# A change to a kernel

A Trainium2 kernel in raw Bass. Each change is traced through the code before it is run; then its result is given, and at the end why.

## The inputs

From the reference program:

~~~python
kernel_name = 'mk_dlrm_tower_d1_rec_r8_0af57e'
~~~

The reference program's inputs, by name, type and shape:

~~~text
r_bottom_mlp_out: float32 [2048, 128]
ids: int32 [2048, 27]
tbl_0: float32 [1000, 128]
tbl_1: float32 [12500, 128]
tbl_2: float32 [1250, 128]
tbl_3: float32 [125000, 128]
tbl_4: float32 [1000, 128]
tbl_5: float32 [12500, 128]
tbl_6: float32 [1250, 128]
tbl_7: float32 [1250, 128]
tbl_8: float32 [1000, 128]
tbl_9: float32 [12500, 128]
tbl_10: float32 [12500, 128]
tbl_11: float32 [12500, 128]
tbl_12: float32 [1000, 128]
tbl_13: float32 [1250, 128]
tbl_14: float32 [1000, 128]
tbl_15: float32 [1000, 128]
tbl_16: float32 [12500, 128]
tbl_17: float32 [12500, 128]
tbl_18: float32 [1250, 128]
tbl_19: float32 [12500, 128]
tbl_20: float32 [1250, 128]
tbl_21: float32 [1250, 128]
tbl_22: float32 [1250, 128]
tbl_23: float32 [1000, 128]
tbl_24: float32 [1250, 128]
tbl_25: float32 [1250, 128]
tbl_26: float32 [1000, 128]
W_top1: float32 [607, 512]
b_top1: float32 [512]
W_top2: float32 [512, 256]
b_top2: float32 [256]
W_top3: float32 [256, 1]
~~~

## The kernel

This version passes the check below.

~~~python
import concourse.bass as bass
from concourse import mybir
from contextlib import ExitStack
B = 2048
F = 27
D = 128
VOCAB = [1000, 12500, 1250, 125000, 1000, 12500, 1250, 1250, 1000, 12500, 12500, 12500, 1000, 1250,
         1000, 1000, 12500, 12500, 1250, 12500, 1250, 1250, 1250, 1000, 1250, 1250, 1000]
N1, N2 = 512, 256
PAIRS = F * (F - 1) // 2
ROWS = 125
SMALLEST = [f for f in range(F) if VOCAB[f] == 8 * ROWS]
NEXT = [f for f in range(F) if VOCAB[f] == 10 * ROWS]
HOT_TABLES = SMALLEST[:4] + NEXT[:1] + SMALLEST[4:6] + NEXT[1:2] + SMALLEST[6:]
HOT = len(HOT_TABLES)
GATHERED_TABLES = [f for f in range(F) if f not in HOT_TABLES]
GATHERED = len(GATHERED_TABLES)
ORDER = HOT_TABLES + GATHERED_TABLES
CHUNKS = [VOCAB[f] // ROWS for f in HOT_TABLES]
HALF = 128
HALVES = B // HALF
TILE = 2 * HALF
WINDOW = 4
WIDE = WINDOW * HALF
OWN = [[(0, 1)], [(2, 3), (4,)], [(5, 6), (7,)], [(8, 9)]]
PARTS = 2
MASKS = 5
SLOTS = 2
STAGES = 3
PAD = 32
PACK = 2
GRAM_ROWS = (PACK - 1) * PAD + F - 1
COLUMNS = 64
STRIPS = 128 // COLUMNS
STRIP = 16
SET = STRIPS * STRIP
SETS = HALF // SET
X_CHUNKS = 3
WEIGHT_LOADS = 6 + X_CHUNKS
SPLIT = 112
Y_COLUMNS = 32
Y_STRIPS = 128 // Y_COLUMNS
def spread(count, most):
    n = -(-count // most)
    sizes = [count // n + (i < count % n) for i in range(n)]
    return [(sum(sizes[:i]), size) for i, size in enumerate(sizes)]
GROUPS = spread(GATHERED, 4)
NG = len(GROUPS)
RING = 2 * NG
BLOCKS = [(F - X_CHUNKS - 3 * r, F - 1 - 3 * r) for r in range(-(-(F - 1) // X_CHUNKS))]
BLOCK_ROW = [sum(n for _, n in BLOCKS[:r]) for r in range(len(BLOCKS))]
X_ROWS = [sum(n for i, n in BLOCKS if i + c > 0) for c in range(X_CHUNKS)]
assert max(X_ROWS) <= 128
LAST = HALVES - 1
TILES = HALVES // 2
UNITS = TILES + 1
BANKS = 3
def used(n, b):
    return (n - b + BANKS - 1) // BANKS
LOOKUPS = [(ks, 0, m + 1) for m in range(WINDOW) for ks in OWN[m]]
FRONT = len(LOOKUPS)
AFTER = []
for h in range(LAST):
    AFTER.append([len(LOOKUPS) + i for i in range(len(OWN[h % WINDOW]))])
    LOOKUPS += [(ks, h + 1, min(WINDOW, LAST - h)) for ks in OWN[h % WINDOW]]
ENTRIES = [CHUNKS[ks[0]] * len(ks) // 2 for ks, _, _ in LOOKUPS]
def entries_to(n):
    return sum(ENTRIES[:n])
def owner(entry):
    return max(n for n in range(len(LOOKUPS)) if entries_to(n) <= entry)
def lookup_fills(n):
    return [("lookup", n, k) for k in LOOKUPS[n][0]]
FRONT_ORDER = [("lookup", 0), ("lookup", 1), ("lookup", 2), ("transpose", 0, 0), ("transpose", 0, 1), ("lookup", 3),
               ("transpose", 0, 2), ("lookup", 4), ("transpose", 0, 3), ("transpose", 0, 4), ("lookup", 5)]
assert FRONT == 6 and NG == 5
FILLS = []
for what in FRONT_ORDER:
    FILLS += lookup_fills(what[1]) if what[0] == "lookup" else [what]
FRONT_FILLS = len(FILLS)
for h in range(HALVES):
    if h > 0:
        FILLS += [("transpose", h, g) for g in range(NG)]
    if h < LAST:
        for n in AFTER[h]:
            FILLS += lookup_fills(n)
NUMBER = {what: n for n, what in enumerate(FILLS)}
def transpose_fill(h, g):
    return NUMBER["transpose", h, g]
def lookup_fill(n, k):
    return NUMBER["lookup", n, k]
def on_scalar(fill):
    what, _, which = FILLS[fill]
    return fill < FRONT_FILLS or what == "lookup" or which % 2 == 1
def unit_columns(u):
    if u < TILES - 1:
        return u % 2, 0, TILE
    return (TILES - 1) % 2, (u - TILES + 1) * HALF, HALF
def build(nc, tables, idx_d, hot_ids_d, bottom_d, w1_d, wa_d, wb_d, b1_d, w2_d, b2_d, w3_d, ident_d, rowid_d, out_d):
    fp32, i32 = mybir.dt.float32, mybir.dt.int32
    f32r = mybir.dt.float32r
    ALU = mybir.AluOpType
    ACT = mybir.ActivationFunctionType
    ctx = ExitStack()
    with ctx:
        def sb(name, shape, dt):
            return ctx.enter_context(nc.sbuf_tensor(name, shape, dt))
        def ps(name, shape):
            return ctx.enter_context(nc.psum_tensor(name, shape, fp32))
        def sem(name):
            return ctx.enter_context(nc.semaphore(name))
        idx = sb("idx", [128, HALVES, GATHERED], i32)
        rows = sb("rows", [128, 2, GATHERED * D], fp32)
        eT = sb("eT", [128, HALF, PAD], fp32)
        eH = sb("eH", [128, HOT, WIDE], fp32)
        pairs = sb("pairs", [128, (F - 1) * HALF], fp32)
        x = sb("x", [128, 2, 2, X_CHUNKS * HALF], fp32)
        bottom = sb("bottom", [128, 2, TILE], fp32)
        parts = [sb(f"parts{k}", [128, PARTS, CHUNKS[k] * D], f32r) for k in range(HOT)]
        mask = sb("mask", [128, MASKS, 2 * WIDE], f32r)
        hot_i = sb("hot_i", [128, SLOTS, 2 * WIDE], i32)
        rowid = sb("rowid", [128, 8 + 10], fp32)
        ident = sb("ident", [128, 128], fp32)
        w1 = sb("w1", [128, X_CHUNKS + 1, N1], fp32)
        w2 = sb("w2", [128, N1 // 128, N2], fp32)
        w3 = sb("w3", [128, N2 // 128, Y_COLUMNS], fp32)
        b1 = sb("b1", [128, N1 // 128], fp32)
        b2 = sb("b2", [128, N2 // 128], fp32)
        h1 = sb("h1", [128, N1 // 128, TILE], fp32)
        wb = h1[:, 0:N1 // TILE, :].rearrange("p m s -> p (m s)")
        h2 = sb("h2", [128, N2 // 128, TILE], fp32)
        y = sb("y", [128, TILE // Y_STRIPS], fp32)
        col_bank = [ps(f"col_bank{b}", [128, 512]) for b in range(BANKS)]
        gram_bank = [ps(f"gram_bank{b}", [128, STRIP // PACK, 32 * PACK]) for b in range(BANKS)]
        mlp_bank = [ps(f"mlp_bank{b}", [128, 2, TILE]) for b in range(2)]
        idx_loaded = sem("idx_loaded")
        gathered = [sem(f"gathered{s}") for s in range(RING)]
        rowid_loaded = sem("rowid_loaded")
        ident_loaded = sem("ident_loaded")
        weights_loaded = sem("weights_loaded")
        w1_summed = sem("w1_summed")
        pads_cleared = sem("pads_cleared")
        table_loaded = [sem(f"table_loaded{s}") for s in range(STAGES)]
        high_made = sem("high_made")
        low_made = sem("low_made")
        hot_ids_loaded = [sem(f"hot_ids_loaded{s}") for s in range(SLOTS)]
        masks_made = sem("masks_made")
        masks_used = sem("masks_used")
        col_full = [sem(f"col_full{b}") for b in range(BANKS)]
        col_copied = [sem(f"col_copied{b}") for b in range(BANKS)]
        hot_copied = sem("hot_copied")
        gram_full = [sem(f"gram_full{b}") for b in range(BANKS)]
        gram_copied = [sem(f"gram_copied{b}") for b in range(BANKS)]
        x_loaded = [sem(f"x_loaded{p}") for p in range(2)]
        last_x_loaded = sem("last_x_loaded")
        bottom_loaded = [sem(f"bottom_loaded{p}") for p in range(2)]
        l1_full = sem("l1_full")
        h1_made = sem("h1_made")
        l2_full = sem("l2_full")
        h2_made = sem("h2_made")
        l3_full = sem("l3_full")
        y_made = sem("y_made")
        y_stored = sem("y_stored")
        def rows_of(h, g):
            first, size = GROUPS[g]
            return rows[:, h % 2, first * D:(first + size) * D]
        def stage_of(k):
            at = (0, 8 * D, 18 * D)[k % STAGES]
            return pairs[:, at:at + CHUNKS[k] * D]
        def row_of(k, c):
            at = c if CHUNKS[k] == 8 else 8 + c
            return rowid[0:ROWS, at:at + 1]
        def gathered_count(h, g):
            n = h * NG + g
            return 16 * sum(GROUPS[k % NG][1] for k in range(n % RING, n + 1, RING))
        def transposed(h, g):
            n = transpose_fill(h, g)
            return eT[:, :, HOT + GROUPS[g][0]:HOT + GROUPS[g][0] + GROUPS[g][1]], \
                col_bank[n % BANKS][:, 0:GROUPS[g][1] * HALF].rearrange("p (f s) -> p s f", s=HALF)
        def looked_up(n, k):
            _, _, wide = LOOKUPS[n]
            first = (WINDOW - wide) * HALF if n < FRONT else 0
            return eH[:, k, first:first + wide * HALF], col_bank[lookup_fill(n, k) % BANKS][:, 0:wide * HALF]
        def pairs_of(s, t, j):
            a = s * SET + t * STRIP
            return pairs[0:F - 1, :].rearrange("p (g s) -> p g s", s=HALF)[:, :, a + j:a + STRIP:PACK]
        def gram_of(b, t, j):
            row = COLUMNS * t + PAD * j
            return gram_bank[b][row:row + F - 1, :, j * (F - 1):(j + 1) * (F - 1)].rearrange("p q g -> p g q")
        def x_block(h, r):
            (i, n), row = BLOCKS[r], BLOCK_ROW[r]
            c = max(0, 1 - i)
            return x[row:row + n, h // 2 % 2, h % 2, c * HALF:X_CHUNKS * HALF], \
                pairs[0:n, (i + c - 1) * HALF:(i + X_CHUNKS - 1) * HALF]
        def layer1_out(u, m):
            if u == TILES:
                return (*col_bank, gram_bank[1].rearrange("p q g -> p (q g)"))[m][:, 0:HALF]
            _, at, size = unit_columns(u)
            return mlp_bank[m // 2][:, m % 2, at:at + size]
        def layer2_out(u, m):
            if u == TILES:
                return gram_bank[2].rearrange("p q g -> p (q g)")[:, m * HALF:(m + 1) * HALF]
            _, at, size = unit_columns(u)
            return mlp_bank[0][:, m, at:at + size]
        def layer3_out(u):
            _, _, size = unit_columns(u)
            if u == TILES:
                return gram_bank[0].rearrange("p q g -> p (q g)")[:, 0:size // Y_STRIPS]
            return mlp_bank[1][:, 0, 0:size // Y_STRIPS]
        block = ctx.enter_context(nc.Block())
        @block.gpsimd
        def _(pool):
            pool.wait_ge(idx_loaded, 16)
            for h in range(HALVES):
                for g, (first, size) in enumerate(GROUPS):
                    before = h * NG + g - RING
                    if before >= 0:
                        n = transpose_fill(before // NG, before % NG)
                        pool.wait_ge(col_full[n % BANKS], n // BANKS + 1)
                    for i in range(size):
                        f = first + i
                        pool.indirect_dma_start(
                            out=rows_of(h, g)[:, i * D:(i + 1) * D], out_offset=None, in_=tables[GATHERED_TABLES[f]],
                            in_offset=bass.IndirectOffsetOnAxis(ap=idx[:, h, f:f + 1], axis=0),
                        ).then_inc(gathered[(h * NG + g) % RING], 16)
            for b in range(BANKS):
                pool.wait_ge(gram_copied[b], STRIPS * used(HALVES * SETS, b))
            for r in range(2, len(BLOCKS), 3):
                out, src = x_block(LAST, r)
                pool.dma_start(out, src).then_inc(last_x_loaded, 16)
        @block.sync
        def _(sp):
            def load_table(k):
                src = tables[HOT_TABLES[k]].rearrange("(p c) d -> p (c d)", c=CHUNKS[k])
                for a, b in ((0, SPLIT), (SPLIT, ROWS)):
                    sp.dma_start(stage_of(k)[a:b, :], src[a:b, :]).then_inc(table_loaded[k % STAGES], 16)
            def load_hot_ids(n):
                ks, _, wide = LOOKUPS[n]
                size = len(ks) * wide * HALF
                if n >= SLOTS:
                    sp.wait_ge(masks_made, entries_to(n - SLOTS + 1))
                src = hot_ids_d[n:n + 1, 0:size]
                sp.dma_start(hot_i[:, n % SLOTS, 0:size], src.broadcast_to([128, size])).then_inc(hot_ids_loaded[n % SLOTS], 16)
            def load_bottom(t):
                if t >= 2:
                    sp.wait_ge(l1_full, 2 * (t - 1))
                sp.dma_start(bottom[:, t % 2, :], bottom_d[:, t * TILE:(t + 1) * TILE]).then_inc(bottom_loaded[t % 2], 16)
            def load_x(h, blocks):
                for b in range(BANKS):
                    sp.wait_ge(gram_copied[b], STRIPS * used((h + 1) * SETS, b))
                for r in blocks:
                    out, src = x_block(h, r)
                    sp.dma_start(out, src).then_inc(x_loaded[h % 2], 16)
            def store_y(t):
                sp.wait_ge(y_made, UNITS if t == TILES - 1 else t + 1)
                parts_of_y = 2 if t == TILES - 1 else 1
                out = out_d[:, t * TILE:(t + 1) * TILE].rearrange("a (h c s) -> c (a h) s", h=parts_of_y, c=Y_STRIPS)
                src = y[0:128:Y_COLUMNS, :].rearrange("c (h s) -> c h s", h=parts_of_y)
                sp.dma_start(out, src).then_inc(y_stored, 16)
            sp.dma_start(idx[:, :, :].rearrange("p h f -> p (h f)"), idx_d).then_inc(idx_loaded, 16)
            load_table(0)
            load_hot_ids(0)
            sp.dma_start(rowid[:, :], rowid_d).then_inc(rowid_loaded, 16)
            load_table(1)
            load_table(2)
            load_hot_ids(1)
            sp.dma_start(ident[:, :], ident_d).then_inc(ident_loaded, 16)
            for k in range(STAGES, HOT):
                sp.wait_ge(low_made, k - STAGES + 1)
                load_table(k)
                if k in (4, 6, 8, 9):
                    load_hot_ids((k + 1) // 2)
            load_hot_ids(FRONT)
            sp.dma_start(w1[:, X_CHUNKS, :], wa_d).then_inc(weights_loaded, 16)
            sp.dma_start(wb, wb_d).then_inc(weights_loaded, 16)
            for c in range(X_CHUNKS):
                sp.dma_start(w1[0:X_ROWS[c], c, :], w1_d[0:X_ROWS[c], c * N1:(c + 1) * N1]).then_inc(weights_loaded, 16)
            sp.dma_start(w2[:, :, :], w2_d.rearrange("(c p) n -> p c n", p=128)).then_inc(weights_loaded, 16)
            sp.dma_start(w3[:, :, :].rearrange("p c m -> p (c m)"), w3_d).then_inc(weights_loaded, 16)
            sp.dma_start(b1[:, :], b1_d).then_inc(weights_loaded, 16)
            sp.dma_start(b2[:, :], b2_d).then_inc(weights_loaded, 16)
            for n in range(FRONT + 1, AFTER[1][0] + 1):
                load_hot_ids(n)
            for h in range(HALVES):
                if h % 2 == 0:
                    load_bottom(h // 2)
                    if h >= 4:
                        store_y(h // 2 - 2)
                load_x(h, range(0, len(BLOCKS), 3) if h == LAST else range(len(BLOCKS)))
                if h + 1 < LAST:
                    for n in AFTER[h + 1][1:] + (AFTER[h + 2][:1] if h + 2 < LAST else []):
                        load_hot_ids(n)
            store_y(TILES - 2)
            store_y(TILES - 1)
            sp.wait_ge(y_stored, 16 * TILES)
        @block.scalar
        def _(act):
            def make_high(k):
                act.wait_ge(table_loaded[k % STAGES], 32 * (k // STAGES) + 32)
                nc.scalar.activation(parts[k][0:ROWS, 0, :], stage_of(k)[0:ROWS, :], ACT.Copy).then_inc(high_made, 1)
            def copy_lookup(n):
                for k in LOOKUPS[n][0]:
                    fill = lookup_fill(n, k)
                    if on_scalar(fill):
                        act.wait_ge(col_full[fill % BANKS], fill // BANKS + 1)
                        out, src = looked_up(n, k)
                        nc.scalar.activation(out, src, ACT.Copy).then_inc(col_copied[fill % BANKS], 1)
            def copy_transposed(h, g):
                fill = transpose_fill(h, g)
                if on_scalar(fill):
                    act.wait_ge(col_full[fill % BANKS], fill // BANKS + 1)
                    out, src = transposed(h, g)
                    nc.scalar.activation(out, src, ACT.Copy).then_inc(col_copied[fill % BANKS], 1)
            def place_hot(h, m):
                at, first, last = (h - m - 1) % WINDOW * HALF, OWN[m][0][0], OWN[m][-1][-1] + 1
                return nc.scalar.activation(eT[:, :, first:last].rearrange("p s f -> p f s"),
                                            eH[:, first:last, at:at + HALF], ACT.Copy)
            def place_early(h):
                for b in range(BANKS):
                    act.wait_ge(gram_full[b], used(h * SETS, b))
                for m in range(WINDOW):
                    if m != (h - 1) % WINDOW:
                        place_hot(h, m)
            def place_late(h):
                for n in AFTER[h - 1]:
                    for k in LOOKUPS[n][0]:
                        fill = lookup_fill(n, k)
                        act.wait_ge(col_copied[fill % BANKS], fill // BANKS + 1)
                place_hot(h, (h - 1) % WINDOW).then_inc(hot_copied, 1)
            def copy_pairs(h):
                if h > 0:
                    act.wait_ge(x_loaded[(h - 1) % 2], 16 * len(BLOCKS) * ((h - 1) // 2 + 1))
                else:
                    act.wait_ge(low_made, HOT)
                for s in range(SETS):
                    n = h * SETS + s
                    act.wait_ge(gram_full[n % BANKS], n // BANKS + 1)
                    for j in range(PACK):
                        last = nc.scalar.activation(pairs_of(s, 1, j), gram_of(n % BANKS, 1, j), ACT.Copy)
                    last.then_inc(gram_copied[n % BANKS], 1)
            def relu1(u, b):
                _, at, size = unit_columns(u)
                act.wait_ge(l1_full, 2 * u + b + 1)
                if u == 0 and b == 0:
                    act.wait_ge(w1_summed, 1)
                for m in range(2 * b, 2 * b + 2):
                    last = nc.scalar.activation(h1[:, m, at:at + size], layer1_out(u, m), ACT.Relu, bias=b1[:, m:m + 1])
                last.then_inc(h1_made, 1)
            def relu2(u):
                _, at, size = unit_columns(u)
                act.wait_ge(l2_full, u + 1)
                for m in range(2):
                    last = nc.scalar.activation(h2[:, m, at:at + size], layer2_out(u, m), ACT.Relu, bias=b2[:, m:m + 1])
                last.then_inc(h2_made, 1)
            def copy_y(u):
                _, at, size = unit_columns(u)
                act.wait_ge(l3_full, u + 1)
                if u > 0:
                    act.wait_ge(y_stored, 16 * min(u, TILES - 1))
                nc.scalar.activation(y[:, at // Y_STRIPS:(at + size) // Y_STRIPS], layer3_out(u), ACT.Copy).then_inc(y_made, 1)
            for k in (0, 1, 2):
                make_high(k)
            copy_lookup(0)
            for k in (3, 4):
                make_high(k)
            copy_lookup(1)
            make_high(5)
            copy_lookup(2)
            copy_transposed(0, 0)
            copy_transposed(0, 1)
            for k in (6, 7):
                make_high(k)
            copy_lookup(3)
            copy_transposed(0, 2)
            make_high(8)
            copy_lookup(4)
            make_high(9)
            copy_transposed(0, 3)
            copy_transposed(0, 4)
            for m in range(WINDOW):
                for n in [n for n in range(FRONT) if LOOKUPS[n][0] in OWN[m]]:
                    if n == FRONT - 1:
                        copy_lookup(n)
                    for k in LOOKUPS[n][0]:
                        fill = lookup_fill(n, k)
                        act.wait_ge(col_copied[fill % BANKS], fill // BANKS + 1)
                last = place_hot(0, m)
            last.then_inc(hot_copied, 1)
            act.wait_ge(weights_loaded, 16 * WEIGHT_LOADS)
            copy_pairs(0)
            place_early(1)
            for n in AFTER[0]:
                copy_lookup(n)
            place_late(1)
            for h in range(1, HALVES):
                for g in range(NG):
                    copy_transposed(h, g)
                if h % 2 == 0 and h >= 4:
                    copy_y(h // 2 - 2)
                copy_pairs(h)
                if h % 2 == 0:
                    relu1(h // 2 - 1, 0)
                elif h >= 3:
                    relu2(h // 2 - 1)
                if h < LAST:
                    place_early(h + 1)
                    for n in AFTER[h]:
                        copy_lookup(n)
                    place_late(h + 1)
                if h % 2 == 0:
                    relu1(h // 2 - 1, 1)
            for b in range(BANKS):
                act.wait_ge(gram_copied[b], STRIPS * used(HALVES * SETS, b))
            for r in range(1, len(BLOCKS), 3):
                out, src = x_block(LAST, r)
                nc.scalar.dma_start(out, src).then_inc(x_loaded[LAST % 2], 16)
            copy_y(TILES - 2)
            relu1(TILES - 1, 0)
            relu1(TILES - 1, 1)
            relu2(TILES - 1)
            for m in range(N1 // 128):
                act.wait_ge(l1_full, 2 * TILES + m + 1)
                nc.scalar.activation(h1[:, m, HALF:TILE], layer1_out(TILES, m), ACT.Relu, bias=b1[:, m:m + 1])\
                    .then_inc(h1_made, 1)
            relu2(TILES)
            for u in range(TILES - 1, UNITS):
                copy_y(u)
        @block.vector
        def _(dve):
            nc.vector.memset(eT[:, :, F:PAD], 0.0).then_inc(pads_cleared, 1)
            def make_masks(n, part=slice(None)):
                ks, _, wide = LOOKUPS[n]
                size = wide * HALF
                dve.wait_ge(hot_ids_loaded[n % SLOTS], 16 * (n // SLOTS) + 16)
                for c in range(ENTRIES[n])[part]:
                    entry = entries_to(n) + c
                    if entry >= MASKS:
                        old = owner(entry - MASKS)
                        at = entry - MASKS - entries_to(old)
                        if at < ENTRIES[old] - 1:
                            dve.wait_ge(masks_used, entries_to(old) - old + at + 1)
                        else:
                            fill = lookup_fill(old, LOOKUPS[old][0][-1])
                            dve.wait_ge(col_full[fill % BANKS], fill // BANKS + 1)
                    ids = hot_i[0:ROWS, n % SLOTS, 0:len(ks) * size]
                    if len(ks) == 2:
                        last = nc.vector.tensor_scalar(mask[0:ROWS, entry % MASKS, 0:2 * size], ids, row_of(ks[0], c), None,
                                                       ALU.is_equal)
                    else:
                        for i in range(2):
                            last = nc.vector.tensor_scalar(mask[0:ROWS, entry % MASKS, i * size:(i + 1) * size], ids,
                                                           row_of(ks[0], 2 * c + i), None, ALU.is_equal)
                    last.then_inc(masks_made, 1)
                    dve.drain()
            def copy_lookup(n):
                for k in LOOKUPS[n][0]:
                    fill = lookup_fill(n, k)
                    if not on_scalar(fill):
                        dve.wait_ge(col_full[fill % BANKS], fill // BANKS + 1)
                        dve.wait_ge(hot_copied, LOOKUPS[n][1])
                        out, src = looked_up(n, k)
                        nc.vector.tensor_copy(out, src).then_inc(col_copied[fill % BANKS], 1)
            def copy_transposed(h, g):
                fill = transpose_fill(h, g)
                if not on_scalar(fill):
                    dve.wait_ge(col_full[fill % BANKS], fill // BANKS + 1)
                    out, src = transposed(h, g)
                    nc.vector.tensor_copy(out, src).then_inc(col_copied[fill % BANKS], 1)
            def copy_pairs(h):
                if h > 0:
                    dve.wait_ge(x_loaded[(h - 1) % 2], 16 * len(BLOCKS) * ((h - 1) // 2 + 1))
                for s in range(SETS):
                    n = h * SETS + s
                    dve.wait_ge(gram_full[n % BANKS], n // BANKS + 1)
                    for j in range(PACK):
                        last = nc.vector.tensor_copy(pairs_of(s, 0, j), gram_of(n % BANKS, 0, j))
                    last.then_inc(gram_copied[n % BANKS], 1)
            dve.wait_ge(rowid_loaded, 16)
            def make_low(k):
                dve.wait_ge(high_made, k + 1)
                nc.vector.tensor_tensor(parts[k][0:ROWS, 1, :], stage_of(k)[0:ROWS, :],
                                        parts[k][0:ROWS, 0, :].bitcast(fp32), ALU.subtract).then_inc(low_made, 1)
            for n in range(FRONT):
                for k in LOOKUPS[n][0]:
                    make_low(k)
                make_masks(n)
            def make_entries(first, end):
                for n in range(FRONT, len(LOOKUPS)):
                    a, b = max(first, entries_to(n)), min(end, entries_to(n + 1))
                    if a < b:
                        make_masks(n, slice(a - entries_to(n), b - entries_to(n)))
            def masks_behind_gram(h):
                n = AFTER[h][0]
                pair_used = entries_to(n + 1) + MASKS
                make_entries(entries_to(n) + MASKS, pair_used)
                copy_lookup(n)
                for single in AFTER[h][1:]:
                    make_entries(pair_used, entries_to(single + 1) + MASKS)
                    copy_lookup(single)
            make_entries(entries_to(FRONT), entries_to(FRONT) + MASKS)
            copy_pairs(0)
            masks_behind_gram(0)
            dve.wait_ge(weights_loaded, 16 * WEIGHT_LOADS)
            nc.vector.tensor_tensor(w1[:, X_CHUNKS, :], w1[:, X_CHUNKS, :], wb, ALU.add).then_inc(w1_summed, 1)
            for h in range(1, HALVES):
                for g in range(NG):
                    copy_transposed(h, g)
                copy_pairs(h)
                if h < LAST:
                    masks_behind_gram(h)
        @block.tensor
        def _(pe):
            def fill_free(fill):
                if fill >= BANKS:
                    pe.wait_ge(col_copied[fill % BANKS], fill // BANKS)
            def look_up(n):
                ks, _, wide = LOOKUPS[n]
                size, chunks = wide * HALF, CHUNKS[ks[0]]
                for k in ks:
                    fill_free(lookup_fill(n, k))
                    if n < FRONT:
                        pe.wait_ge(low_made, k + 1)
                for c in range(chunks):
                    entry = entries_to(n) + c * len(ks) // 2
                    if len(ks) == 2 or c % 2 == 0:
                        pe.wait_ge(masks_made, entry + 1)
                    for i, k in enumerate(ks):
                        fill = lookup_fill(n, k)
                        at = (i if len(ks) == 2 else c % 2) * size
                        for part in range(PARTS):
                            last = nc.tensor.matmul(
                                col_bank[fill % BANKS][:, 0:size], parts[k][0:ROWS, part, c * D:(c + 1) * D],
                                mask[0:ROWS, entry % MASKS, at:at + size], start=(c == 0 and part == 0),
                                stop=(c == chunks - 1 and part == PARTS - 1))
                        if c == chunks - 1:
                            last.then_inc(col_full[fill % BANKS], 1)
                    if c < chunks - 1 and (len(ks) == 2 or c % 2 == 1):
                        last.then_inc(masks_used, 1)
            def transpose(h, g):
                fill = transpose_fill(h, g)
                pe.wait_ge(gathered[(h * NG + g) % RING], gathered_count(h, g))
                fill_free(fill)
                for i in range(GROUPS[g][1]):
                    last = nc.tensor.transpose(col_bank[fill % BANKS][:, i * HALF:(i + 1) * HALF],
                                               rows_of(h, g)[:, i * D:(i + 1) * D], ident[:, :])
                last.then_inc(col_full[fill % BANKS], 1)
            def multiply_pairs(h):
                for fill in (transpose_fill(h, NG - 2), transpose_fill(h, NG - 1)):
                    pe.wait_ge(col_copied[fill % BANKS], fill // BANKS + 1)
                pe.wait_ge(hot_copied, h + 1)
                for s in range(SETS):
                    n = h * SETS + s
                    if n >= BANKS:
                        pe.wait_ge(gram_copied[n % BANKS], STRIPS * (n // BANKS))
                    for q in range(STRIP // PACK):
                        for t in range(STRIPS):
                            a = s * SET + t * STRIP + q * PACK
                            last = nc.tensor.matmul(
                                gram_bank[n % BANKS][COLUMNS * t:COLUMNS * t + GRAM_ROWS, q, 0:PACK * (F - 1)],
                                eT[:, a:a + PACK, :].rearrange("p s f -> p (s f)")[:, 0:GRAM_ROWS],
                                eT[:, a:a + PACK, 1:F], start=True, stop=True)
                    last.then_inc(gram_full[n % BANKS], 1)
            def layer1(u, blocks):
                buf, at, size = unit_columns(u)
                for m in blocks:
                    if m == 0:
                        for half in ((0, 1) if u < TILES - 1 else (0,)):
                            pe.wait_ge(x_loaded[half], 16 * len(BLOCKS) * (u + 1))
                        pe.wait_ge(bottom_loaded[buf], 16 * (u // 2 + 1))
                        if u > 0:
                            pe.wait_ge(h2_made, u)
                    if m == 2 and u > 0:
                        pe.wait_ge(y_made, u)
                    nc.tensor.matmul(layer1_out(u, m), w1[:, X_CHUNKS, m * 128:(m + 1) * 128], bottom[:, buf, at:at + size],
                                     start=True, stop=False)
                    for c in range(X_CHUNKS):
                        k = X_ROWS[c]
                        last = nc.tensor.matmul(layer1_out(u, m).rearrange("p (h s) -> p h s", s=HALF),
                                                w1[0:k, c, m * 128:(m + 1) * 128],
                                                x[0:k, buf, at // HALF:(at + size) // HALF, c * HALF:(c + 1) * HALF],
                                                start=False, stop=(c == X_CHUNKS - 1))
                    if m % 2 == 1:
                        last.then_inc(l1_full, 1)
            def last_layer1_bottom():
                pe.wait_ge(gram_copied[1], STRIPS * used(HALVES * SETS, 1))
                for m in range(N1 // 128):
                    nc.tensor.matmul(layer1_out(TILES, m), w1[:, X_CHUNKS, m * 128:(m + 1) * 128],
                                     bottom[:, (TILES - 1) % 2, HALF:TILE], start=True, stop=False)
            def last_layer1_pairs():
                direct = sum(1 for r in range(len(BLOCKS)) if r % 3 != 2)
                pe.wait_ge(x_loaded[LAST % 2], 16 * (len(BLOCKS) * (TILES - 1) + direct))
                pe.wait_ge(last_x_loaded, 16 * (len(BLOCKS) - direct))
                for m in range(N1 // 128):
                    for c in range(X_CHUNKS):
                        k = X_ROWS[c]
                        last = nc.tensor.matmul(layer1_out(TILES, m), w1[0:k, c, m * 128:(m + 1) * 128],
                                                x[0:k, (TILES - 1) % 2, 1, c * HALF:(c + 1) * HALF],
                                                start=False, stop=(c == X_CHUNKS - 1))
                    last.then_inc(l1_full, 1)
            def layer2(u):
                _, at, size = unit_columns(u)
                pe.wait_ge(h1_made, 2 * u + (2 if u < TILES else 4))
                for m in range(N2 // 128):
                    for c in range(N1 // 128):
                        last = nc.tensor.matmul(layer2_out(u, m), w2[:, c, m * 128:(m + 1) * 128],
                                                h1[:, c, at:at + size], start=(c == 0), stop=(c == N1 // 128 - 1))
                last.then_inc(l2_full, 1)
            def layer3(u):
                _, at, size = unit_columns(u)
                pe.wait_ge(h2_made, u + 1)
                part = size // Y_STRIPS
                for c in range(N2 // 128):
                    for t in range(Y_STRIPS):
                        last = nc.tensor.matmul(layer3_out(u)[t * Y_COLUMNS:(t + 1) * Y_COLUMNS, :], w3[:, c, :],
                                                h2[:, c, at + t * part:at + (t + 1) * part],
                                                start=(c == 0), stop=(c == N2 // 128 - 1))
                last.then_inc(l3_full, 1)
            for what, *which in FRONT_ORDER:
                if what == "lookup":
                    look_up(*which)
                else:
                    if which[1] == 0:
                        pe.wait_ge(ident_loaded, 16)
                    transpose(*which)
            pe.wait_ge(pads_cleared, 1)
            multiply_pairs(0)
            for n in AFTER[0]:
                look_up(n)
            for h in range(1, LAST):
                for g in range(NG):
                    transpose(h, g)
                if h % 2 == 0:
                    if h >= 4:
                        layer3(h // 2 - 2)
                    if h == 2:
                        pe.wait_ge(weights_loaded, 16 * WEIGHT_LOADS)
                        pe.wait_ge(w1_summed, 1)
                    layer1(h // 2 - 1, range(2))
                elif h >= 3:
                    layer2(h // 2 - 1)
                multiply_pairs(h)
                for n in AFTER[h]:
                    look_up(n)
                if h % 2 == 0:
                    layer1(h // 2 - 1, range(2, 4))
            for g in range(NG):
                transpose(LAST, g)
            layer2(TILES - 2)
            multiply_pairs(LAST)
            layer3(TILES - 2)
            layer1(TILES - 1, range(4))
            last_layer1_bottom()
            layer2(TILES - 1)
            last_layer1_pairs()
            layer2(TILES)
            layer3(TILES - 1)
            layer3(TILES)
def kernel(**inputs):
    import numpy as np
    import concourse.bacc as bacc
    from concourse.bass_utils import run_bass_kernel_spmd
    nc = bacc.Bacc("TRN2", target_bir_lowering=False, num_devices=1)
    arrays = {}
    def put(name, a):
        a = np.ascontiguousarray(a)
        arrays[name] = a
        return nc.dram_tensor(name, a.shape, mybir.dt.from_np(a.dtype), kind="ExternalInput").ap()
    ids = np.asarray(inputs["ids"])
    w_top1 = np.asarray(inputs["W_top1"])
    w1_pairs = np.zeros((max(X_ROWS), X_CHUNKS, N1), w_top1.dtype)
    for (first, n), row in zip(BLOCKS, BLOCK_ROW):
        for i in range(max(first, 1), first + X_CHUNKS):
            for j in range(i):
                a, b = max(ORDER[i], ORDER[j]), min(ORDER[i], ORDER[j])
                w1_pairs[row + j, i - first] = w_top1[D + a * (a - 1) // 2 + b]
    hot_ids = np.zeros((len(LOOKUPS), 2 * WIDE), ids.dtype)
    for n, (ks, first, wide) in enumerate(LOOKUPS):
        part = ids[first * HALF:(first + wide) * HALF, [HOT_TABLES[k] for k in ks]]
        hot_ids[n, 0:part.size] = part.T.reshape(-1)
    w_top3 = np.asarray(inputs["W_top3"])
    w3_padded = np.zeros((128, N2 // 128, Y_COLUMNS), w_top3.dtype)
    w3_padded[:, :, 0] = w_top3.reshape(N2 // 128, 128).T
    row_ids = [np.arange(128 * c, dtype=np.float32).reshape(128, c) for c in (8, 10)]
    tables = [put(f"in_tbl_{f}", inputs[f"tbl_{f}"]) for f in range(F)]
    args = [
        put("in_gather_ids", ids[:, GATHERED_TABLES].reshape(HALVES, HALF, GATHERED).transpose(1, 0, 2).reshape(HALF, -1)),
        put("in_hot_ids", hot_ids),
        put("in_bottom", np.asarray(inputs["r_bottom_mlp_out"]).T),
        put("in_w1_pairs", w1_pairs.reshape(-1, X_CHUNKS * N1)),
        put("in_w1_bottom_a", w_top1[0:D]),
        put("in_w1_bottom_b", w_top1[D + PAIRS:]),
        put("in_b1", np.asarray(inputs["b_top1"]).reshape(N1 // 128, 128).T),
        put("in_w2", inputs["W_top2"]),
        put("in_b2", np.asarray(inputs["b_top2"]).reshape(N2 // 128, 128).T),
        put("in_w3", w3_padded.reshape(128, -1)),
        put("in_identity", np.eye(128, dtype=np.float32)),
        put("in_row_of_chunk", np.concatenate(row_ids, axis=1)),
    ]
    out = nc.dram_tensor("out_y", (1, B), mybir.dt.float32, kind="ExternalOutput").ap()
    build(nc, tables, *args, out)
    r = run_bass_kernel_spmd(nc, [arrays], core_ids=[0])
    return r.results[0]["out_y"].reshape(B, 1)
~~~

## The check

Each version is built for the chip and then run in the instruction-level simulator with its race detector on. The run must end, and the outputs must be finite and agree with the reference within bounds. A version can fail by a data race, a semaphore race, a deadlock, NaN or inf, wrong values, a read of memory that it has not written, or a refusal by the build. The simulator fills memory that was never written with NaN and refuses most reads of bytes that still belong to an earlier tile.

## Change 1, to the kernel above

~~~diff
--- before.py
+++ after.py
@@ -57,7 +57,7 @@
 BANKS = 3
 def used(n, b):
     return (n - b + BANKS - 1) // BANKS
-LOOKUPS = [(ks, 0, m + 1) for m in range(WINDOW) for ks in OWN[m]]
+LOOKUPS = [(ks, 0, m + 1) for m in range(WINDOW) for ks in OWN[m] if len(ks) == 2]
 FRONT = len(LOOKUPS)
 AFTER = []
 for h in range(LAST):
@@ -70,16 +70,22 @@
     return max(n for n in range(len(LOOKUPS)) if entries_to(n) <= entry)
 def lookup_fills(n):
     return [("lookup", n, k) for k in LOOKUPS[n][0]]
-FRONT_ORDER = [("lookup", 0), ("lookup", 1), ("lookup", 2), ("transpose", 0, 0), ("transpose", 0, 1), ("lookup", 3),
-               ("transpose", 0, 2), ("lookup", 4), ("transpose", 0, 3), ("transpose", 0, 4), ("lookup", 5)]
-assert FRONT == 6 and NG == 5
+LATE = {ks[0]: m for m in range(WINDOW) for ks in OWN[m] if len(ks) == 1}
+SPLITS = [k for k in range(HOT) if k not in LATE] + list(LATE)
+EXTRA = [[k for k, m in LATE.items() if h <= m] for h in range(max(LATE.values()) + 1)]
+EXTRA_IDS = [(h, k) for h, ks in enumerate(EXTRA) for k in ks]
+def groups_of(h):
+    return range(NG + (h < len(EXTRA)))
+FRONT_ORDER = [("lookup", 0), ("lookup", 1), ("transpose", 0, 0), ("transpose", 0, 1), ("lookup", 2),
+               ("transpose", 0, 2), ("transpose", 0, 3), ("transpose", 0, 4), ("transpose", 0, 5), ("lookup", 3)]
+assert FRONT == 4 and NG == 5
 FILLS = []
 for what in FRONT_ORDER:
     FILLS += lookup_fills(what[1]) if what[0] == "lookup" else [what]
 FRONT_FILLS = len(FILLS)
 for h in range(HALVES):
     if h > 0:
-        FILLS += [("transpose", h, g) for g in range(NG)]
+        FILLS += [("transpose", h, g) for g in groups_of(h)]
     if h < LAST:
         for n in AFTER[h]:
             FILLS += lookup_fills(n)
@@ -108,7 +114,7 @@
             return ctx.enter_context(nc.psum_tensor(name, shape, fp32))
         def sem(name):
             return ctx.enter_context(nc.semaphore(name))
-        idx = sb("idx", [128, HALVES, GATHERED], i32)
+        idx = sb("idx", [128, HALVES * GATHERED + len(EXTRA_IDS)], i32)
         rows = sb("rows", [128, 2, GATHERED * D], fp32)
         eT = sb("eT", [128, HALF, PAD], fp32)
         eH = sb("eH", [128, HOT, WIDE], fp32)
@@ -132,6 +138,7 @@
         col_bank = [ps(f"col_bank{b}", [128, 512]) for b in range(BANKS)]
         gram_bank = [ps(f"gram_bank{b}", [128, STRIP // PACK, 32 * PACK]) for b in range(BANKS)]
         mlp_bank = [ps(f"mlp_bank{b}", [128, 2, TILE]) for b in range(2)]
+        extra_gathered = [sem(f"extra_gathered{h}") for h in range(len(EXTRA))]
         idx_loaded = sem("idx_loaded")
         gathered = [sem(f"gathered{s}") for s in range(RING)]
         rowid_loaded = sem("rowid_loaded")
@@ -164,8 +171,11 @@
             first, size = GROUPS[g]
             return rows[:, h % 2, first * D:(first + size) * D]
         def stage_of(k):
-            at = (0, 8 * D, 18 * D)[k % STAGES]
+            at = SPLITS.index(k) % STAGES * 8 * D
             return pairs[:, at:at + CHUNKS[k] * D]
+        def extra_row(h, k):
+            at = (h % 2 * len(LATE) + list(LATE).index(k)) * D
+            return h1[:, 2:4, :].rearrange("p m s -> p (m s)")[:, at:at + D]
         def row_of(k, c):
             at = c if CHUNKS[k] == 8 else 8 + c
             return rowid[0:ROWS, at:at + 1]
@@ -174,6 +184,11 @@
             return 16 * sum(GROUPS[k % NG][1] for k in range(n % RING, n + 1, RING))
         def transposed(h, g):
             n = transpose_fill(h, g)
+            if g == NG:
+                ks = EXTRA[h]
+                step = ks[1] - ks[0] if len(ks) == 2 else 1
+                return eT[:, :, ks[0]:ks[-1] + 1:step], \
+                    col_bank[n % BANKS][:, 0:len(ks) * HALF].rearrange("p (f s) -> p s f", s=HALF)
             return eT[:, :, HOT + GROUPS[g][0]:HOT + GROUPS[g][0] + GROUPS[g][1]], \
                 col_bank[n % BANKS][:, 0:GROUPS[g][1] * HALF].rearrange("p (f s) -> p s f", s=HALF)
         def looked_up(n, k):
@@ -220,8 +235,18 @@
                         f = first + i
                         pool.indirect_dma_start(
                             out=rows_of(h, g)[:, i * D:(i + 1) * D], out_offset=None, in_=tables[GATHERED_TABLES[f]],
-                            in_offset=bass.IndirectOffsetOnAxis(ap=idx[:, h, f:f + 1], axis=0),
+                            in_offset=bass.IndirectOffsetOnAxis(ap=idx[:, h * GATHERED + f:h * GATHERED + f + 1], axis=0),
                         ).then_inc(gathered[(h * NG + g) % RING], 16)
+                if h < len(EXTRA):
+                    if h >= 2:
+                        n = transpose_fill(h - 2, NG)
+                        pool.wait_ge(col_full[n % BANKS], n // BANKS + 1)
+                    for k in EXTRA[h]:
+                        at = HALVES * GATHERED + EXTRA_IDS.index((h, k))
+                        pool.indirect_dma_start(
+                            out=extra_row(h, k), out_offset=None, in_=tables[HOT_TABLES[k]],
+                            in_offset=bass.IndirectOffsetOnAxis(ap=idx[:, at:at + 1], axis=0),
+                        ).then_inc(extra_gathered[h], 16)
             for b in range(BANKS):
                 pool.wait_ge(gram_copied[b], STRIPS * used(HALVES * SETS, b))
             for r in range(2, len(BLOCKS), 3):
@@ -232,7 +257,7 @@
             def load_table(k):
                 src = tables[HOT_TABLES[k]].rearrange("(p c) d -> p (c d)", c=CHUNKS[k])
                 for a, b in ((0, SPLIT), (SPLIT, ROWS)):
-                    sp.dma_start(stage_of(k)[a:b, :], src[a:b, :]).then_inc(table_loaded[k % STAGES], 16)
+                    sp.dma_start(stage_of(k)[a:b, :], src[a:b, :]).then_inc(table_loaded[SPLITS.index(k) % STAGES], 16)
             def load_hot_ids(n):
                 ks, _, wide = LOOKUPS[n]
                 size = len(ks) * wide * HALF
@@ -256,19 +281,19 @@
                 out = out_d[:, t * TILE:(t + 1) * TILE].rearrange("a (h c s) -> c (a h) s", h=parts_of_y, c=Y_STRIPS)
                 src = y[0:128:Y_COLUMNS, :].rearrange("c (h s) -> c h s", h=parts_of_y)
                 sp.dma_start(out, src).then_inc(y_stored, 16)
-            sp.dma_start(idx[:, :, :].rearrange("p h f -> p (h f)"), idx_d).then_inc(idx_loaded, 16)
-            load_table(0)
+            sp.dma_start(idx[:, :], idx_d).then_inc(idx_loaded, 16)
+            load_table(SPLITS[0])
             load_hot_ids(0)
             sp.dma_start(rowid[:, :], rowid_d).then_inc(rowid_loaded, 16)
-            load_table(1)
-            load_table(2)
+            load_table(SPLITS[1])
+            load_table(SPLITS[2])
             load_hot_ids(1)
             sp.dma_start(ident[:, :], ident_d).then_inc(ident_loaded, 16)
-            for k in range(STAGES, HOT):
-                sp.wait_ge(low_made, k - STAGES + 1)
-                load_table(k)
-                if k in (4, 6, 8, 9):
-                    load_hot_ids((k + 1) // 2)
+            for i in range(STAGES, HOT):
+                sp.wait_ge(low_made, i - 1 if i == HOT - 1 else i - STAGES + 1)
+                load_table(SPLITS[i])
+                if i in (4, 6):
+                    load_hot_ids(i // 2)
             load_hot_ids(FRONT)
             sp.dma_start(w1[:, X_CHUNKS, :], wa_d).then_inc(weights_loaded, 16)
             sp.dma_start(wb, wb_d).then_inc(weights_loaded, 16)
@@ -295,7 +320,8 @@
         @block.scalar
         def _(act):
             def make_high(k):
-                act.wait_ge(table_loaded[k % STAGES], 32 * (k // STAGES) + 32)
+                i = SPLITS.index(k)
+                act.wait_ge(table_loaded[i % STAGES], 32 * (i // STAGES) + 32)
                 nc.scalar.activation(parts[k][0:ROWS, 0, :], stage_of(k)[0:ROWS, :], ACT.Copy).then_inc(high_made, 1)
             def copy_lookup(n):
                 for k in LOOKUPS[n][0]:
@@ -311,7 +337,8 @@
                     out, src = transposed(h, g)
                     nc.scalar.activation(out, src, ACT.Copy).then_inc(col_copied[fill % BANKS], 1)
             def place_hot(h, m):
-                at, first, last = (h - m - 1) % WINDOW * HALF, OWN[m][0][0], OWN[m][-1][-1] + 1
+                ks = [k for k in sum(OWN[m], ()) if h >= len(EXTRA) or k not in EXTRA[h]]
+                at, first, last = (h - m - 1) % WINDOW * HALF, ks[0], ks[-1] + 1
                 return nc.scalar.activation(eT[:, :, first:last].rearrange("p s f -> p f s"),
                                             eH[:, first:last, at:at + HALF], ACT.Copy)
             def place_early(h):
@@ -357,25 +384,21 @@
                 if u > 0:
                     act.wait_ge(y_stored, 16 * min(u, TILES - 1))
                 nc.scalar.activation(y[:, at // Y_STRIPS:(at + size) // Y_STRIPS], layer3_out(u), ACT.Copy).then_inc(y_made, 1)
-            for k in (0, 1, 2):
+            for k in SPLITS[0:3]:
                 make_high(k)
             copy_lookup(0)
-            for k in (3, 4):
+            for k in SPLITS[3:6]:
                 make_high(k)
             copy_lookup(1)
-            make_high(5)
-            copy_lookup(2)
             copy_transposed(0, 0)
             copy_transposed(0, 1)
-            for k in (6, 7):
+            for k in SPLITS[6:8]:
                 make_high(k)
-            copy_lookup(3)
-            copy_transposed(0, 2)
-            make_high(8)
-            copy_lookup(4)
-            make_high(9)
-            copy_transposed(0, 3)
-            copy_transposed(0, 4)
+            copy_lookup(2)
+            for g in (2, 3, 4, 5):
+                copy_transposed(0, g)
+            for k in LATE:
+                make_high(k)
             for m in range(WINDOW):
                 for n in [n for n in range(FRONT) if LOOKUPS[n][0] in OWN[m]]:
                     if n == FRONT - 1:
@@ -392,7 +415,7 @@
                 copy_lookup(n)
             place_late(1)
             for h in range(1, HALVES):
-                for g in range(NG):
+                for g in groups_of(h):
                     copy_transposed(h, g)
                 if h % 2 == 0 and h >= 4:
                     copy_y(h // 2 - 2)
@@ -476,7 +499,7 @@
                     last.then_inc(gram_copied[n % BANKS], 1)
             dve.wait_ge(rowid_loaded, 16)
             def make_low(k):
-                dve.wait_ge(high_made, k + 1)
+                dve.wait_ge(high_made, SPLITS.index(k) + 1)
                 nc.vector.tensor_tensor(parts[k][0:ROWS, 1, :], stage_of(k)[0:ROWS, :],
                                         parts[k][0:ROWS, 0, :].bitcast(fp32), ALU.subtract).then_inc(low_made, 1)
             for n in range(FRONT):
@@ -496,13 +519,17 @@
                 for single in AFTER[h][1:]:
                     make_entries(pair_used, entries_to(single + 1) + MASKS)
                     copy_lookup(single)
-            make_entries(entries_to(FRONT), entries_to(FRONT) + MASKS)
+            for k in LATE:
+                make_low(k)
+            ahead = entries_to(FRONT) + MASKS
+            make_entries(entries_to(FRONT), ahead - 2)
             copy_pairs(0)
+            make_entries(ahead - 2, ahead)
             masks_behind_gram(0)
             dve.wait_ge(weights_loaded, 16 * WEIGHT_LOADS)
             nc.vector.tensor_tensor(w1[:, X_CHUNKS, :], w1[:, X_CHUNKS, :], wb, ALU.add).then_inc(w1_summed, 1)
             for h in range(1, HALVES):
-                for g in range(NG):
+                for g in groups_of(h):
                     copy_transposed(h, g)
                 copy_pairs(h)
                 if h < LAST:
@@ -517,8 +544,8 @@
                 size, chunks = wide * HALF, CHUNKS[ks[0]]
                 for k in ks:
                     fill_free(lookup_fill(n, k))
-                    if n < FRONT:
-                        pe.wait_ge(low_made, k + 1)
+                    if n < FRONT or k in LATE and n == AFTER[LATE[k]][1]:
+                        pe.wait_ge(low_made, SPLITS.index(k) + 1)
                 for c in range(chunks):
                     entry = entries_to(n) + c * len(ks) // 2
                     if len(ks) == 2 or c % 2 == 0:
@@ -537,14 +564,19 @@
                         last.then_inc(masks_used, 1)
             def transpose(h, g):
                 fill = transpose_fill(h, g)
-                pe.wait_ge(gathered[(h * NG + g) % RING], gathered_count(h, g))
+                if g == NG:
+                    pe.wait_ge(extra_gathered[h], 16 * len(EXTRA[h]))
+                    sources = [extra_row(h, k) for k in EXTRA[h]]
+                else:
+                    pe.wait_ge(gathered[(h * NG + g) % RING], gathered_count(h, g))
+                    sources = [rows_of(h, g)[:, i * D:(i + 1) * D] for i in range(GROUPS[g][1])]
                 fill_free(fill)
-                for i in range(GROUPS[g][1]):
-                    last = nc.tensor.transpose(col_bank[fill % BANKS][:, i * HALF:(i + 1) * HALF],
-                                               rows_of(h, g)[:, i * D:(i + 1) * D], ident[:, :])
+                for i, src in enumerate(sources):
+                    last = nc.tensor.transpose(col_bank[fill % BANKS][:, i * HALF:(i + 1) * HALF], src, ident[:, :])
                 last.then_inc(col_full[fill % BANKS], 1)
             def multiply_pairs(h):
-                for fill in (transpose_fill(h, NG - 2), transpose_fill(h, NG - 1)):
+                for g in groups_of(h)[-3:]:
+                    fill = transpose_fill(h, g)
                     pe.wait_ge(col_copied[fill % BANKS], fill // BANKS + 1)
                 pe.wait_ge(hot_copied, h + 1)
                 for s in range(SETS):
@@ -626,7 +658,7 @@
             for n in AFTER[0]:
                 look_up(n)
             for h in range(1, LAST):
-                for g in range(NG):
+                for g in groups_of(h):
                     transpose(h, g)
                 if h % 2 == 0:
                     if h >= 4:
@@ -679,10 +711,12 @@
     w_top3 = np.asarray(inputs["W_top3"])
     w3_padded = np.zeros((128, N2 // 128, Y_COLUMNS), w_top3.dtype)
     w3_padded[:, :, 0] = w_top3.reshape(N2 // 128, 128).T
+    gather_ids = ids[:, GATHERED_TABLES].reshape(HALVES, HALF, GATHERED).transpose(1, 0, 2)
+    extra_ids = [ids[h * HALF:(h + 1) * HALF, [HOT_TABLES[k]]] for h, k in EXTRA_IDS]
     row_ids = [np.arange(128 * c, dtype=np.float32).reshape(128, c) for c in (8, 10)]
     tables = [put(f"in_tbl_{f}", inputs[f"tbl_{f}"]) for f in range(F)]
     args = [
-        put("in_gather_ids", ids[:, GATHERED_TABLES].reshape(HALVES, HALF, GATHERED).transpose(1, 0, 2).reshape(HALF, -1)),
+        put("in_gather_ids", np.concatenate([gather_ids.reshape(HALF, -1)] + extra_ids, axis=1)),
         put("in_hot_ids", hot_ids),
         put("in_bottom", np.asarray(inputs["r_bottom_mlp_out"]).T),
         put("in_w1_pairs", w1_pairs.reshape(-1, X_CHUNKS * N1)),
~~~

### Trace

1. Diff in order.
- `LOOKUPS` front keeps only pair lookups, so FRONT becomes 4. `LATE`, `SPLITS`, `EXTRA`, `EXTRA_IDS` and `groups_of` are new; `FRONT_ORDER` and `FILLS` renumber the col_bank fills.
- `idx` becomes 2-D with extra columns; semaphores `extra_gathered` are added.
- `stage_of` places stages at 0, 8D, 16D of `pairs`; `extra_row` lives in `h1[:, 2:4]`.
- `transposed` gets a g == NG case; pool gathers extra rows; SP loads tables in SPLITS order with a special last wait.
- Scalar: order of highs and copies, `place_hot` range. Vector: waits in `make_low`, late lows, split mask entries. Tensor: `look_up` wait, `transpose` sources, `multiply_pairs` waits. Host: ids concatenated.

2. Constants. HOT is 10, with chunks 8,8,8,8,10,8,8,10,8,8. GATHERED is 17, with groups 4,4,3,3,3. LATE = {4:1, 7:2}; SPLITS = 0,1,2,3,5,6,8,9,4,7; EXTRA = [[4,7],[4,7],[7]]. Five extra id columns give idx width 277, and the host array is 272+5 columns. All remaining paired lookups have 8 chunks, so `row_of(ks[0], c)` suits both members.

3. Coverage: does each half get tables 4 and 7? AFTER[0]=[4], AFTER[1]=[5,6], AFTER[2]=[7,8]. Lookup 6 (table 4) covers halves 2 to 5 and lookup 8 (table 7) halves 3 to 6. Extra rows give table 4 for halves 0,1 and table 7 for 0,1,2. `place_hot` at h=0,1 uses 2:4 and 5:7; at h=2, m=1 uses 2:5, after lookup 6 through `place_late(2)`; m=2 stays 5:7. At h=3, m=2 takes 5:8 at column 0. No unwritten eH bytes are read, and each eT column is written once per half.

4. Extra transpose output. `eT[:, :, 4:8:3]` names columns 4 and 7; for h=2 it is 7:8. Source is `col_bank[:, 0:256]` viewed p s f, shape [128,128,2]. Group 5 is odd, hence on scalar for h=1,2; front fills are all scalar. Can this overwrite eT while the previous gram reads it? `place_early(h)` on the same FIFO waits every `gram_full` before it. Closed.

5. Fill numbering: l0=0,1; l1=2,3; t0=4; t1=5; l2=6,7; t2..t5=8..11; l3=12,13. FRONT_FILLS=14; l4=14,15; half 1 transposes 16..21. PE issues the same order, and `fill_free` waits for fill n-3 on the bank. `multiply_pairs(1)` waits fills 19,20,21, one per bank; PE already waited 16..18 to start those. For h=15, `range(5)[-3:]` gives 2,3,4, also three banks.

6. Staging in `pairs` (26D wide). SPLITS index 8 (table 4) takes 16D..26D, exactly to the end. Index 9 (table 7) takes 0..10D, which overlaps stage 1's 8D..16D, where index 7 sits. Could it overwrite table 9's staging? The line `sp.wait_ge(low_made, i - 1 if i == HOT - 1 ...)` demands 8, and low 8 is index 7's. Index 8 needs low_made 6, the previous stage 2 user. `table_loaded` counts: index 8 waits 96, index 9 waits 128; each earlier pair of DMAs finished before the next was issued. Holds.

7. Front deadlock check. Scalar: highs 0-2, copy l0, highs 3-5, copy l1, t0, t1, highs 6-7, copy l2, t2..t5, highs 8-9, then placement with copy l3. Vector: lows 0-1, masks 0..7, lows 2-3, masks 8..15, lows 4-5, masks 16..23, lows 6-7, masks 24..31, lows 8-9.
- SP at i=4 stops on masks_made 8, which needs only PE l0. At i=6 it stops on masks_made 16, needing PE l1, whose fill 3 needs copy l0, and that precedes highs 3-5.
- High 9 blocks scalar until low_made 8. Low 8 precedes masks 24..31, so no dependence on l3.
- Masks 29 on need PE l3, which needs t5 and fills 9, 10 copied; scalar copies t2..t5 before highs 8-9. No cycle.
- `load_hot_ids(4)` needs masks_made 24, also before l3.

8. Mask entries across gram: `make_entries(32, 35)`, `copy_pairs(0)`, `make_entries(35, 37)`, then 37..44. Entry 35 replaces 30: masks_used ≥ 24-3+6+1 = 28, and lookup 3's seventh release is 7*3+7 = 28. Entry 36 replaces 31, waiting col_full of lookup 3's last fill. Entries 40..44 need ids of lookup 5, loaded by `range(5, 6)` after masks_made 32. Ids 6 and 7 load after gram copies of half 0, and DVE does `copy_pairs(0)` without them. Entry 44 replaces 39, met by PE lookup 4 right after `multiply_pairs(0)`. Does the mask delay stall the gram? `multiply_pairs(0)` needs no mask from entry 35 on.

9. `pairs` as gram output: scalar's `copy_pairs(0)` waits low_made 10; vector's own copy follows both late lows, with mask instructions and drains between. Late highs are complete since each low waits high_made index+1. Scalar emits highs in SPLITS order, so counts name the right table.

10. `extra_row` in h1: offsets 0,128,256,384 of 512 within m=2,3; `wb` uses m=0,1. Half 2's single gather reuses offset 128 after waiting col_full of fill 11, transpose(0,5). First relu into m=2,3 is `relu1(0,1)` at the end of h=2, after scalar copied transpose(2,5) having waited its col_full; PE had read the rows by then, and the gathers had landed. `extra_gathered[h]` counts 32,32,16, each waited in full, as the Trainium skill's DMA page requires of completion counts. Each row is fully written before the transpose reads it.

11. Pool order: extras of h=2 wait a transpose of half 0, which depends on nothing later in the pool queue. The renumbered `transpose_fill` serves the ring waits unchanged.

12. Late parts: `look_up(6)` waits low_made 9 and `look_up(8)` waits 10; later lookups follow on PE. The `or ... and` grouping evaluates `AFTER[LATE[k]][1]` only for tables 4 and 7, where two entries exist.

13. Space: 211,104 bytes per partition before, 20 more for idx, so 211,124 against the about 208 KiB that the Trainium skill's SBUF page leaves usable. Three more semaphores stay below the 256 on the core, of which some are reserved. All new operands are fp32 SBUF into PE transposes, PSUM into ScalarE, and indirect DMA into SBUF.

14. No fault survives. The riskiest new access is the ten-chunk table 7 stage running into stage 1, closed by the low_made 8 wait; next is the use of h1 for gathered rows, closed by scalar's col_full wait before `relu1(0, 1)`. The forecast is a pass.

Verdict before the run: it passes the check (chance of passing: 88 in 100).

### Result

The version passed the check. It also gave the right result on a Trainium2 chip.

## Why change 1 passed

A near version deadlocked:

~~~text
DeadlockException: Deadlock detected!
simulate(): machine quiescent with 7 timeline(s) still parked — deadlock:
  Core 0: SP waits for DVE, DVE waits for ACT, ACT waits for SP.
  Core 0: SP is stuck at I-997 (DMACopy, kernel.py:260): low_made (Sem123) is 7 and must be >= 8. DVE I-2030 (TensorTensor, kernel.py:503) would add 1, but DVE is stuck at it; 2 more instructions would add to it.
  Core 0: DVE is stuck at I-2030 (TensorTensor, kernel.py:503): high_made (Sem122) is 9 and must be >= 10. ACT I-1316 (Activation, kernel.py:325) would add 1, but ACT is stuck at it.
[cut]
~~~

From that version to this one:

~~~diff
--- before.py
+++ after.py
@@ -500,5 +500,5 @@
             dve.wait_ge(rowid_loaded, 16)
             def make_low(k):
-                dve.wait_ge(high_made, k + 1)
+                dve.wait_ge(high_made, SPLITS.index(k) + 1)
                 nc.vector.tensor_tensor(parts[k][0:ROWS, 1, :], stage_of(k)[0:ROWS, :],
                                         parts[k][0:ROWS, 0, :].bitcast(fp32), ALU.subtract).then_inc(low_made, 1)
~~~

The place most easily broken is the new order of the split tables. `high_made` and `low_made` are plain counts, and ScalarE now makes highs in `SPLITS` order: 0,1,2,3,5,6,8,9,4,7. `make_low` must therefore wait for the table's place in that order: `dve.wait_ge(high_made, SPLITS.index(k) + 1)`. Table 9 is at index 7, so its low needs 8.

The near version kept `k + 1`. Lows 0,1,2,3,5,6,8 complete, the last waiting for 9, which table 4's high supplies. The low of table 9 then asks for 10. The message shows DVE stuck there with `high_made` 9 and `low_made` 7. The tenth high is table 7's, and ACT waits for its load. SP holds that load at `sp.wait_ge(low_made, i - 1 if i == HOT - 1 else i - STAGES + 1)`, which needs 8. That is the printed cycle SP, DVE, ACT.

SP's wait of 8 is itself needed: table 7's ten chunks, at 0 to 10D of `pairs`, run into table 9's stage, 8D to 16D. With the right index, low 9 needs only eight highs, so SP reaches 8. In the kernel before the change, highs were made in order 0 to 9, so `k + 1` was the right count. The rule comes from the code.

The trace in hindsight. The forecast was right. Step 9 decided it: "each low waits high_made index+1", with highs in `SPLITS` order. Step 7 found no cycle and named the tight spot, "High 9 blocks scalar until low_made 8", but did not quote the vector wait that keeps it open. Step 6 gives the reason for the 8. The space total recounts to 211,124 bytes. The pass settles the doubts about the late stage, the gathered rows in `h1` and the split masks for the simulator; the right result on the chip is a separate run.

To carry over. When a change reorders the producers behind a counting semaphore, check that every wait on it uses the item's place in the new order, above all where a buffer is reused only after a later count.
